# A change to a kernel

A Trainium2 kernel in raw Bass. Each change is traced through the code before it is run; then its result is given, and at the end why.

## The inputs

From the reference program:

~~~python
kernel_name = 'mk_decoder_postln_d1_seqx_r8_eb2bc0'
~~~

The reference program's inputs, by name, type and shape:

~~~text
x: float32 [2, 256, 512]
ctx_4096: float32 [2, 512, 512]
L0_attn_w_attn: float32 [512, 1536]
L0_attn_b_attn: float32 [1536]
L0_attn_w_proj: float32 [512, 512]
L0_attn_b_proj: float32 [512]
L0_xattn_Wq: float32 [512, 4096]
L0_xattn_Wk: float32 [512, 1024]
L0_xattn_Wv: float32 [512, 1024]
L0_xattn_Wo: float32 [4096, 512]
L0_xattn_q_norm_w: float32 [128]
L0_xattn_k_norm_w: float32 [128]
L0_ffn_up: float32 [16, 32, 128]
L0_ffn_down: float32 [16, 128, 32]
L0_ffn_perm: int32 [512]
~~~

## The kernel

This version passes the check below. Parts that the changes do not touch are left out, as marked.

~~~python
from contextlib import ExitStack
import concourse.bass as bass
from concourse import mybir
P = 128
ALU = mybir.AluOpType
ACT = mybir.ActivationFunctionType
AX = mybir.AxisListType
F32 = mybir.dt.float32
F32R = mybir.dt.float32r
I32 = mybir.dt.int32
B, S, D = 2, 256, 512
TOK = B * S
# ... lines 13 to 15 left out
CT = C // P
# ... lines 17 to 36 left out
class Tensors:
    def __init__(self, nc, ctx):
        self.nc, self.ctx = nc, ctx
    def sb(self, name, shape, dt=F32):
        return self.ctx.enter_context(self.nc.sbuf_tensor(name, shape, dt))
    def sem(self, name):
        return self.ctx.enter_context(self.nc.semaphore(name))
HB = SA_HEADS * B
PER_TILE = P // SA_DIM
LT = S // P
ROWS = B * (CT + LT)
# ... lines 48 to 52 left out
def order_of_work():
# ... lines 54 to 57 left out
    def copy_keys(n, g):
        if (n, g) not in copied and n < ROWS:
# ... lines 60 to 155 left out
    order += [("WH", 2), ("WL", 0), ("WL", 1), ("WH", 3)]
    parts(1)
    for j in range(UT):
        order.append(("XS", j))
        parts(1)
        if j == 0:
            order += [("QM", (1, 1)), ("WL", 2), ("WL", 3)]
        order.append(("XM", j))
        if j > 0:
            order.append(("XI", j - 1))
        order.append(("XE", j))
    parts(1)
    order.append(("XI", UT - 1))
    parts(max(0, ROWS * PARTS - q))
    parts(4)
    order += [("XS", UT), ("XS", UT + 1)]
    parts(1)
    assert q == ROWS * PARTS + 5
    return order
def self_attention_and_keys(nc, d, k):
    with ExitStack() as ctx:
        t = Tensors(nc, ctx)
        xT_hi, xT_lo = k.x1_hi, k.x1_lo
        w_raw = k.wq_raw
        w_hi = t.sb("w_hi", [P, 4, KT, D], F32R)
        w_lo = t.sb("w_lo", [P, 4, KT, D], F32R)
        qT, kT_even, kT_odd, bias, s_sb, pT, cT_hi, cT_lo = k.of_first_stage
        SLOT = (0, 1, 2, 3, 0, 1, 2)
        ON_VECTOR, ON_POOL = (0, 1, 2, 4, 6, 8), (3, 5, 7)
        padded = [v[:].rearrange("p t (g e) -> p t g e", e=2 * SA_DIM) for v in (k.q_sq, k.q)]
        NCOLS = 3 * KT + 2
        col_rows = t.sb("col_rows", [NCOLS, P])
        cols = t.sb("cols", [P, NCOLS])
        nw = t.sb("nw", [P, 1])
        even = t.sb("even", [P, 1])
        odd = t.sb("odd", [P, 1])
        even_bias = t.sb("even_bias", [P, KT])
        minus_half = k.minus_half
        c_raw, rel = k.k_raw0[:, 0:D], k.k_raw0[:, D:D + S]
        proj_bias = pT[:, 0, 0:2, :].rearrange("p i t -> p (i t)")[:, 0:D]
        nm = t.sb("nm_self", [P, 2, QUAD, 2])
        rsum = t.sb("rsum_self", [P, 2, QUAD, 2])
        rinv = t.sb("rinv_self", [P, 2, QUAD, 2])
        stats = t.sb("stats1", [P, TT, 6])
        mv = t.sb("mv1", [P, TT, 2])
        var = t.sb("var1", [P, TT])
        rstd = t.sb("rstd1", [P, TT])
        k_rows = t.sb("k_rows", [P, KVH, HD])
        k_sq = t.sb("k_sq", [P, KVH // 2, HD])
        k_ss = t.sb("k_ss", [P, KVH])
        k_ms = t.sb("k_ms", [P, KVH])
        k_inv = t.sb("k_inv", [P, KVH])
        kT_st = t.sb("kT_st", [P, KVH, P])
        v_st = t.sb("v_st", [P, KVH, HD])
        x, bank, ident = k.x, k.bank, k.ident
        bias_in, proj_bias_in = t.sem("bias_in"), t.sem("proj_bias_in")
        x_in = [t.sem(f"x_in{j}") for j in range(TT)]
        w_in = [t.sem(f"w_in{i}") for i in range(KT)]
        const, mask, zeros = t.sem("const_ready"), t.sem("mask_ready"), t.sem("zeros_ready")
        xt_ps, xt_hi, xt_lo = t.sem("xt_ps"), t.sem("xt_hi"), t.sem("xt_lo")
        w_his, w_los, late_los = t.sem("w_his"), t.sem("w_los"), t.sem("late_los")
        col_ps, col_out, nw_made = t.sem("col_ps"), t.sem("col_out"), t.sem("nw_made")
        qk_ps, q_out, k_out = t.sem("qk_ps"), t.sem("q_out"), t.sem("k_out")
        k_odd_out = t.sem("k_odd_out")
        v_ps, v_out = t.sem("v_ps"), t.sem("v_out")
        bias_made = t.sem("alibi_made")
        s_ps, s_half, s_out = t.sem("s_ps_self"), t.sem("s_half_self"), t.sem("s_out_self")
        p_made, rinv_made, norm_made = t.sem("p_made_self"), t.sem("rinv_made_self"), t.sem("norm_made_self")
        pt_ps, pt_out, o_ps = t.sem("pt_ps_self"), t.sem("pt_out_self"), t.sem("o_ps_self")
        at_hi, at_lo = t.sem("at_hi_self"), t.sem("at_lo_self")
        xb_made = t.sem("xb_made")
        y_ps, y_sum, y_stats, y_mv = t.sem("y_ps1"), t.sem("y_sum1"), t.sem("y_stats1"), t.sem("y_mv1")
        var_made, rstd_made, x1_made = t.sem("var_made1"), t.sem("rstd_made1"), t.sem("x1_made")
        x1t_ps, x1t_hi, x1t_lo = t.sem("x1t_ps"), t.sem("x1t_hi"), t.sem("x1t_lo")
        c_in = t.sem("c_in")
        ct_ps, ct_hi, ct_lo = t.sem("ct_ps"), t.sem("ct_hi"), t.sem("ct_lo")
        g_ps = t.sem("group_ps")
        kg_out, ksq_made, kss_made, kms_made = t.sem("kg_out"), t.sem("ksq_made"), t.sem("kss_made"), t.sem("kms_made")
        kinv_made, knrm_made = t.sem("kinv_made"), t.sem("knrm_made")
        vg_out, vg_late = t.sem("vg_out"), t.sem("vg_late")
# ... lines 236 to 242 stand in the diff
        before = {4: ("V", 0), 7: ("V", 3), 5: ("V", 1), 6: ("V", 2)}
        place, quad, rows_over = {}, 0, {}
        ring_uses = 0
        for what, a in ORDER:
            if what == "S":
                quad = a
            if what == "XT" and quad < NQ - 1:
                place[what, a] = 0, ("E", quad)
                rows_over[quad + 1] = a
                continue
            if what in ("T", "PV", "CT", "KT", "XT", "QT"):
                at = RING[ring_uses % 2]
                ring_uses += 1
            elif what == "Y" and a[1] == 0 or what == "part" and a[1] % 2 == 0 and a[0] < ROWS:
                at = GROUPS[sum(1 for e in place if e[0] in ("Y", "part")) % 2]
            else:
                continue
            place[what, a] = at, before[at]
            before[at] = what, a
        def bank_of(what, a):
            if what == "part":
                a = (a[0], a[1] - a[1] % 2)
            elif what == "Y":
                a = (a, 0)
            return place[what, a][0]
        def tokens(j):
            return slice(j * P, (j + 1) * P)
        def half_keys(p):
            return slice(p * HALF, (p + 1) * HALF)
        def first_tile(j):
            g, tt = j // 2, j % 2
            return g, tt, slice(tt * GRP + g, tt * GRP + g + 1)
        def rows_of(n):
            b, j = (n % B, n // B) if n < B * CT else ((n - B * CT) // LT, CT + (n - B * CT) % LT)
            return b * KTL + j
        def split_of(p, i):
            if p < 7:
                return w_hi[:, SLOT[p], i, :], w_lo[:, SLOT[p], i, :]
            return k.wq_hi[:, i, :], k.wq_lo[:, i, :]
        @block.sync
        def _(sp):
            def load_weights(p):
                name, g = (("w_attn", 0), ("w_attn", 1), ("w_attn", 2), ("Wk", 0), ("Wk", 1), ("Wv", 0), ("Wv", 1),
                           ("w_proj", 0), ("Wq", 0), ("Wq", 1))[p]
                for i in range(KT):
                    if p > 0 and p - 1 in ON_VECTOR:
                        sp.wait_ge(w_los, KT * ON_VECTOR.index(p - 1) + i + 1)
                    elif p > 0:
                        sp.wait_ge(late_los, KT * ON_POOL.index(p - 1) + i + 1)
                    sp.dma_start(w_raw[:, i, :], d[name][i * P:(i + 1) * P, g * D:(g + 1) * D]).then_inc(w_in[i], 16)
            def load_context(n):
                if n >= 1:
                    sp.wait_ge(ct_ps, n)
                sp.dma_start(c_raw, d["ctx"][n % 2, n // 2 * P:(n // 2 + 1) * P, :]).then_inc(c_in, 16)
            for i in range(TT):
                sp.dma_start(x[:, i, :], d["x"].rearrange("b s d -> (b s) d")[tokens(i), :]).then_inc(x_in[i], 16)
            load_weights(0)
            sp.dma_start(col_rows[0:3 * KT, :], d["b_attn"].rearrange("(m p) -> m p", p=P)).then_inc(bias_in, 16)
            sp.dma_start(col_rows[3 * KT:3 * KT + 1, :], d["q_norm"].rearrange("(a n) -> a n", a=1)).then_inc(bias_in, 16)
            sp.dma_start(col_rows[3 * KT + 1:NCOLS, :], d["k_norm"].rearrange("(a n) -> a n", a=1)).then_inc(bias_in, 16)
            load_weights(1)
            sp.dma_start(proj_bias, d["b_proj"].rearrange("(a n) -> a n", a=1).to_broadcast([P, D])).then_inc(proj_bias_in, 16)
            load_weights(2)
            load_context(0)
            for p in range(3, 7):
                load_weights(p)
            load_context(1)
            v_view = k.v_dram.rearrange("h p (n e) -> p h n e", e=HD)
            k_view = k.kT_dram.rearrange("h p (n e) -> p h n e", e=P)
            for n in range(ROWS):
                if n + 2 < B * CT:
                    load_context(n + 2)
                if n == 1:
                    load_weights(7)
                if n == 4:
                    load_weights(8)
                if n == B * CT + LT - 1:
                    load_weights(9)
                if n == B * CT + LT:
                    sp.wait_ge(k_store, 16 * n)
# ... lines 323 to 327 left out
                sp.wait_ge(vg_out, n + 1)
                sp.wait_ge(vg_late, n + 1)
                sp.dma_start(v_view[:, :, rows_of(n), :], v_st[:]).then_inc(v_store, 16)
                sp.wait_ge(kt_out, 2 * n + 2)
                sp.dma_start(k_view[:, :, rows_of(n), :], kT_st[:]).then_inc(k_store, 16)
        @block.gpsimd
        def _(pool):
# ... lines 335 to 372 left out
            for what, a in ORDER:
# ... lines 374 to 381 left out
                elif what == "part":
                    n, r = a
                    if r in (3, 5) and n < ROWS:
# ... lines 385 to 407 left out
        @block.scalar
        def _(act):
# ... lines 410 to 428 left out
            def keys_transposed(n, g):
# ... lines 430 to 432 left out
                nc.scalar.activation(kT_st[:, GH * g:GH * (g + 1), :].rearrange("p h e -> p (h e)"),
                                     bank[:, bank_of("KT", (n, g)), :], ACT.Copy, scale=nw[:]).then_inc(kt_out, 1)
            def part(n, r):
                if r == 0 and n >= 1:
# ... lines 437 to 439 left out
                    nc.scalar.activation(v_st[:, GH:KVH, :].rearrange("p h e -> p (h e)"),
                                         bank[:, bank_of("part", (n - 1, 6)), :], ACT.Copy).then_inc(vg_late, 1)
# ... lines 442 to 533 left out
        @block.vector
        def _(dve):
# ... lines 536 to 575 left out
            def take_values(n):
# ... lines 577 to 579 left out
                nc.vector.tensor_copy(v_st[:, 0:GH, :].rearrange("p h e -> p (h e)"),
                                      bank[:, bank_of("part", (n, 4)), :]).then_inc(vg_out, 1)
            def part(n, r):
                if n == ROWS:
# ... lines 584 to 687 left out
        @block.tensor
        def _(pe):
            def drained(what, a):
# ... lines 691 to 701 left out
                elif held == "KT":
                    pe.wait_ge(kt_out, 2 * i[0] + i[1] + 1)
# ... lines 704 to 711 left out
                elif i[1] == 4:
                    pe.wait_ge(vg_out, i[0] + 1)
                else:
                    pe.wait_ge(vg_late, i[0] + 1)
# ... lines 716 to 794 left out
            def part(n, r):
                if n == ROWS:
                    return
                if r % 2 == 0:
                    drained("part", (n, r))
                    if n == 0 and 3 + r // 2 in ON_POOL:
                        pe.wait_ge(late_los, KT * (ON_POOL.index(3 + r // 2) + 1))
                    elif n == 0:
                        pe.wait_ge(w_los, KT * (ON_VECTOR.index(3 + r // 2) + 1))
                if n < B * CT:
                    if r == 0:
                        pe.wait_ge(ct_lo, n + 1)
                    rows_hi, rows_lo = cT_hi[:, n % 2, :, :], cT_lo[:, n % 2, :, :]
                else:
                    if r == 0:
                        pe.wait_ge(x1t_lo, n - B * CT + 1)
                    w = tokens(n - B * CT)
                    rows_hi, rows_lo = xT_hi[:, :, w], xT_lo[:, :, w]
                slot = SLOT[3 + r // 2]
                for i in range(2 * (r % 2), 2 * (r % 2) + 2):
                    last = three_passes(nc, bank[:, bank_of("part", (n, r)), :], rows_hi[:, i, :], rows_lo[:, i, :],
                                        w_hi[:, slot, i, :], w_lo[:, slot, i, :], i == 0, i == KT - 1)
                if r % 2:
                    last.then_inc(g_ps, 1)
            for what, a in ORDER:
                if what == "V":
                    values(a)
                elif what == "S":
                    scores(a)
                elif what == "T":
                    transposes(*a)
                elif what == "PV":
                    weigh_values(a)
                elif what == "CT":
                    context_transposes(a)
                elif what == "KT":
                    key_transposes(*a)
                elif what == "part":
                    part(*a)
                elif what == "Y":
                    j, half = a
                    if half == 0:
                        pe.wait_ge(late_los, 3 * KT)
                        pe.wait_ge(at_lo, KT * (j // LT + 1))
                        drained("Y", a)
                    for i in (2 * half, 2 * half + 1):
                        last = three_passes(nc, bank[:, bank_of("Y", j), :], xT_hi[:, i, tokens(j)], xT_lo[:, i, tokens(j)],
                                            k.wq_hi[:, i, :], k.wq_lo[:, i, :], i == 0, i == KT - 1)
                    if half:
                        last.then_inc(y_ps, 1)
                elif what == "XT":
                    pe.wait_ge(x1_made, a + 1)
                    drained("XT", a)
                    for i in range(KT):
                        last = nc.tensor.transpose(bank[:, bank_of("XT", a), tokens(i)], x[:, a, i * P:(i + 1) * P], ident[:])
                    last.then_inc(x1t_ps, 1)
                elif what == "Q":
                    pe.wait_ge(x1t_lo, a + 1)
                    if a == 0:
                        pe.wait_ge(s_out, QUAD * NQ)
                        pe.wait_ge(w_los, 6 * KT)
                    for i in range(KT):
                        last = three_passes(nc, bank[:, a, :], xT_hi[:, i, tokens(a)], xT_lo[:, i, tokens(a)],
                                            k.wq_hi[:, i, :], k.wq_lo[:, i, :], i == 0, i == KT - 1)
                    last.then_inc(q_ps, 1)
                elif what == "QT":
                    pe.wait_ge(q_rows_out, a + 1)
                    drained("QT", a)
                    for g in range(GRP):
                        last = nc.tensor.transpose(bank[:, bank_of("QT", a), tokens(g)], k.q[:, a, g * HD:(g + 1) * HD], ident[:])
                    last.then_inc(k.ring_full, 1)
                elif what == "XS":
                    g, tt, _ = first_tile(a)
                    if a == 0:
                        pe.wait_ge(k.ring_out, 2)
                        pe.wait_ge(k.k_split, 2)
                        pe.wait_ge(ss_part, 4 * GRP)
                    elif a >= 2:
                        pe.wait_ge(k.exp_made, a - 1)
                    for a_hi, k_part, start, stop in ((k.qT_hi, k.k_hi, True, False), (k.qT_hi, k.k_lo, False, False),
                                                      (k.qT_lo, k.k_hi, False, True)):
                        for p in range(2):
# ... lines 877 to 882 stand in the diff
RING = 3
FILLERS = ((("W", 2), ("QT", 2), ("QT", 3), ("W", 3)),
           (("Q", 0), None, None, ("Q", 1)),
           (("Q", 2), ("QT", 0), ("QT", 1), ("W", 0)),
           (("Q", 3), None, None, ("W", 1)))
FIRST_FILLERS = ((("Q", 0), ("QT", 2), ("QT", 3), ("Q", 1)),
                 (("Q", 2), None, None, None),
                 (("Q", 3), ("QT", 0), ("QT", 1), ("W", 0)),
                 (None, None, None, ("W", 1)))
LAST_FILLERS = ((("W", 2), ("QT", 2), ("QT", 3), None),
                (("W", 3), None, None, None),
                (None, None, None, ("W", 0)),
                (("WA", 1), None, None, ("WB", 1)))
class Turn:
    BEFORE = 2
    EACH = UNITS * KTL + 2 * TT + TT
    def __init__(self, i, first=False, more=True, ahead=True):
        self.i, self.first, self.more, self.ahead = i, first, more, ahead
        begin, shift = (self.BEFORE, 0) if first else (self.BEFORE - 2 + self.EACH * i, self.BEFORE - 2)
        shift = self.BEFORE if first else shift
        self.use, self.bank = {}, {}
        n = 0
        for s in range(UNITS):
            for what, a in self.tensor_order(s):
                if what in ("T", "Q", "QT", "W"):
                    self.use[s, what, a] = begin + n
                    self.bank[s, what, a] = 4 + (shift + n) % RING
                    n += 1
        self.end = begin + n
        self.pieces = 2 + 4 * PIECE * i - (0 if more else PIECE)
    def fillers(self, s):
        kept = []
        for f in (FIRST_FILLERS if self.first else FILLERS if self.more else LAST_FILLERS)[s]:
            from_before = s == 0 and f is not None and f[0] == "W"
            of_next = f is not None and (f[0] == "Q" or s == 2 and f[0] == "QT")
            kept.append(None if from_before and self.first or of_next and not self.more else f)
        return kept
    def scored(self, s):
        return self.more or s < UNITS - 1
    def tensor_order(self, s):
        f = self.fillers(s)
        order = [("T", 0), ("S", 0), ("T", 1), f[0], f[1], ("T", 2), ("O", 0), ("S", 1), ("T", 3), ("O", 1),
                 ("S", 2), ("T", 4), ("O", 2), ("S", 3), ("T", 5), ("O", 3), f[2], f[3], ("O", 4), ("O", 5)]
        if not self.scored(s):
            order.append(order.pop(-3))
        return [e for e in order if e is not None and (e[0] != "S" or self.scored(s))]
    def scalar_order(self, s):
        f = self.fillers(s)
        order = [("T", 0), ("T", 1), ("E", 0), f[0], f[1], ("T", 2), ("T", 3), ("E", 1), ("T", 4), ("E", 2),
                 ("T", 5), ("E", 3), f[2], f[3], ("O", 0)]
        return [e for e in order if e is not None and (e[0] != "E" or self.scored(s))]
    def vector_order(self, s):
        f = self.fillers(s)
        order = [("T", 0), ("M", 0), ("T", 1), ("I", 0), f[0], f[1], ("T", 2), ("M", 1), ("T", 3), ("M", 2), ("I", 1),
                 ("T", 4), ("M", 3), ("I", 2), ("T", 5), ("I", 3), f[2], f[3], ("O", 0)]
        if not self.scored(s):
            order.append(order.pop(-2))
        return [e for e in order if e is not None and (e[0] not in "MI" or self.scored(s))]
assert Turn.EACH % RING == 0
def cross_attention(nc, d, k):
    with ExitStack() as ctx:
        t = Tensors(nc, ctx)
        k_raw = (k.k_raw0, t.sb("xk_raw1", [P, KEYS]))
        v_hi = t.sb("xv_hi", [P, B, KEYS], F32R)
        v_lo = t.sb("xv_lo", [P, B, KEYS], F32R)
        wq_raw, wq_hi, wq_lo = k.wq_raw, k.wq_hi, k.wq_lo
        wo_hi = t.sb("wo_hi", [P, GRP, D], F32R)
        wo_lo = t.sb("wo_lo", [P, GRP, D], F32R)
        q, q_sq, q_ss, q_ms, q_inv, q_rms, minus_half = k.q, k.q_sq, k.q_ss, k.q_ms, k.q_inv, k.q_rms, k.minus_half
        pT_hi = t.sb("pT_hi", [P, KTL, UT * P], F32R)
        pT_lo = t.sb("pT_lo", [P, KTL, UT * P], F32R)
        oT_hi = t.sb("oT_hi", [P, GRP, TOK], F32R)
        oT_lo = t.sb("oT_lo", [P, GRP, TOK], F32R)
        wo_raw = t.sb("wo_raw", [P, GRP, D])
        x, bank, ident = k.x, k.bank, k.ident
        qT_hi, qT_lo, k_hi, k_lo, v_raw = k.qT_hi, k.qT_lo, k.k_hi, k.k_lo, k.v_raw
        prob, mx, nm, rsum, rinv = k.prob, k.mx, k.nm, k.rsum, k.rinv
        k_in, v_in = k.k_in, k.v_in
        wq_in, wo_in = t.sem("wq_in"), t.sem("wo_in")
        piece_hi = t.sem("piece_hi")
        k_split, ring_full, ring_out = k.k_split, k.ring_full, k.ring_out
        v_split, wq_split, wo_split = t.sem("xv_split"), k.wq_split, t.sem("wo_split")
        q_out, qt_his = t.sem("xq_out"), k.qt_his
        ss_part, ms_made = t.sem("ss_part"), t.sem("ms_made")
        first_values_hi = t.sem("first_values_hi")
        flag, begun = k.flag, t.sem("begun")
        inv_made, rms_made = t.sem("inv_made"), t.sem("rms_made")
        s_full, mx_made, nm_made = k.s_full, k.mx_made, k.nm_made
        exp_made, rinv_made, prob_made = k.exp_made, k.rinv_made, k.prob_made
        pt_his = t.sem("pt_his")
        o_full, o_his, o_out = t.sem("o_full"), t.sem("o_his"), t.sem("o_out")
        second_full, second_out = t.sem("second_tile_full"), t.sem("second_tile_out")
        SECOND_BANK = 3
        x_stats, x_mv, var_made, rstd_made, x2_made = t.sem("x_stats"), t.sem("x_mv"), k.var_made, k.rstd_made, k.x2_made
        perm_in, index_made, perm_made, matrix_made = (t.sem("perm_in"), t.sem("index_made"), t.sem("perm_made"),
                                                       k.matrix_made)
# ... lines 979 to 985 stand in the diff
                body(Turn(i))
            body(Turn(KVH - 2, ahead=False))
            body(Turn(KVH - 1, more=False, ahead=False))
        def first_bank(use):
            return 4 + use % RING
        last_use = Turn(KVH - 1, more=False, ahead=False).end
        last_banks = [4 + (last_use + r) % RING for r in range(2)]
        k.last_bank = last_banks[1]
        def tile_of(u, j):
            return 2 * (u % 2) + j // 2, 2 * (u // 2) + j % 2
        def column(u, j):
            g, tt = tile_of(u, j)
            return slice(tt * GRP + g, tt * GRP + g + 1)
        def columns(b):
            return slice(2 * b * GRP, 2 * (b + 1) * GRP)
        @block.sync
        def _(sp):
            wq_view = d["Wq"].rearrange("(k p) (h n) -> h p k n", p=P, n=D)
            wo_view = d["Wo"].rearrange("(h g p) n -> h p g n", p=HD, g=GRP)
            def load_keys(b, i):
                sp.dma_start(k_raw[b][:], k.kT_dram[i, :, b * KEYS:(b + 1) * KEYS]).then_inc(k_in[b], 16)
            def load_values(b, i):
                sp.dma_start(v_raw[:, b, :], k.v_dram[i, :, b * KEYS:(b + 1) * KEYS]).then_inc(v_in[b], 16)
            def load_wq(i):
                sp.dma_start(wq_raw[:], wq_view[i, :, :, :]).then_inc(wq_in, 16)
            def load_wo(i):
                sp.dma_start(wo_raw[:], wo_view[i, :, :, :]).then_inc(wo_in, 16)
            sp.wait_ge(k.v_store, 16 * ROWS)
            sp.wait_ge(k.k_store, 16 * ROWS)
            load_keys(1, 0)
            load_values(1, 0)
            load_wo(0)
            sp.wait_ge(k_split, 2)
            load_keys(0, 1)
            sp.wait_ge(v_split, 2)
            load_values(0, 1)
            sp.wait_ge(k_split, 4)
            load_keys(1, 1)
            sp.wait_ge(wq_split, PIECE)
            load_wq(2)
            def this_head(i):
                sp.wait_ge(v_split, PIECE * i + 4)
                load_values(1, i + 1)
                sp.wait_ge(wo_split, PIECE * i + PIECE)
                load_wo(i + 1)
            def next_head(i):
                sp.wait_ge(k_split, PIECE * i + 6)
                load_keys(0, i + 2)
                sp.wait_ge(v_split, PIECE * i + 6)
                load_values(0, i + 2)
                sp.wait_ge(k_split, PIECE * i + 8)
                load_keys(1, i + 2)
            with sp.Fori(0, KVH - 3) as i:
                this_head(i)
                next_head(i)
                sp.wait_ge(wq_split, PIECE * i + 2 * PIECE)
                load_wq(i + 3)
            this_head(KVH - 3)
            next_head(KVH - 3)
            this_head(KVH - 2)
            sp.wait_ge(wq_split, PIECE * (KVH - 1))
            sp.dma_start(perm_row_i, d["perm"].rearrange("(a n) -> a n", a=1).to_broadcast([P, D])).then_inc(perm_in, 16)
            sp.dma_start(perm_cols_i, d["perm"].rearrange("(k p) -> p k", p=P), allow_slow_non_contiguous=True)\
                .then_inc(perm_in, 16)
        @block.gpsimd
        def _(pool):
            awaited = pool.alloc_register("awaited")
            def wait_alone(sem, value):
                if not isinstance(value, int):
                    pool.reg_mov(awaited, value)
                    value = awaited
                pool.wait_ge(begun, 1)
                pool.wait_ge(sem, value)
            def split(hi, lo, raw, count, done):
                nc.gpsimd.tensor_scalar(hi, raw, 1.0, 1.0, ALU.mult, ALU.mult).then_inc(piece_hi, 1)
                pool.wait_ge(piece_hi, count + 1)
                nc.gpsimd.tensor_tensor(lo, raw, f32(hi), ALU.subtract).then_inc(done, 1)
            def keys(b, piece, i, count):
                w = slice(piece * HALF, (piece + 1) * HALF)
                wait_alone(k_in[b], 16 * i + 16)
# ... lines 1066 to 1157 left out
        @block.scalar
# ... lines 1159 to 1201 left out
        @block.vector
# ... lines 1203 to 1306 left out
        @block.tensor
# ... lines 1308 to 1424 left out
        feed_forward(nc, d, k, block)
def feed_forward(nc, d, k, block):
    with ExitStack() as ctx:
        t = Tensors(nc, ctx)
# ... lines 1429 to 1442 left out
        x, bank, ident, gather, scatter = k.x, k.bank, k.ident, k.gather, k.scatter
# ... lines 1444 to 1469 left out
        @block.sync
# ... lines 1471 to 1483 left out
        @block.gpsimd
# ... lines 1485 to 1503 left out
        @block.scalar
# ... lines 1505 to 1537 left out
        @block.vector
# ... lines 1539 to 1604 left out
        @block.tensor
# ... lines 1606 to 1688 left out
            down_products(0)
            up_products(3)
            down_products(1)
            down_products(2)
            residual(0)
            residual(1)
            down_products(3)
            residual(2)
            pe.wait_ge(k.matrix_made, 2 * KT)
            for j in range(2):
                for i in range(KT - 1):
                    scatter_group(i, j)
            for j in range(2):
                scatter_group(KT - 1, j)
            for i in range(KT):
                scatter_group(i, 2)
            for half in range(2):
                residual(TT - 1, half)
                for i in range(KT):
                    scatter_group(i, TT - 1, half)
class Kept:
    pass
def handed_on(nc, k, ctx):
    t = Tensors(nc, ctx)
    with ExitStack() as early:
        first = Tensors(nc, early)
        k.of_first_stage = (first.sb("qT", [P, KT, TOK]), first.sb("kT_even", [P, KT, TOK]),
                            first.sb("kT_odd", [P, KT, TOK]), first.sb("alibi", [P, QUAD, S]),
                            first.sb("s_self", [P, 2, QUAD, 3 * P]), first.sb("pT_self", [P, 2, QUAD, 3 * P]),
                            first.sb("cT_hi", [P, 2, KT, P], F32R), first.sb("cT_lo", [P, 2, KT, P], F32R))
    k.qT_hi = t.sb("qT_hi", [P, GRP, TOK], F32R)
    k.qT_lo = t.sb("qT_lo", [P, GRP, TOK], F32R)
    k.k_hi = t.sb("xk_hi", [P, B, KEYS], F32R)
    k.k_lo = t.sb("xk_lo", [P, B, KEYS], F32R)
    k.prob = t.sb("prob", [P, 2 * UT, KEYS])
    k.v_raw = t.sb("xv_raw", [P, B, KEYS])
    k.mx = t.sb("x_mx", [P, 2 * UT])
    k.nm = t.sb("x_nm", [P, 2 * UT])
    k.rsum = t.sb("x_rsum", [P, 2 * UT])
    k.rinv = t.sb("x_rinv", [P, 2 * UT])
    t.sb("rest_of_first_stage", [P, 4 * KT * P - B * KEYS - 8 * UT])
    k.v_in = [t.sem("xv_in0"), t.sem("xv_in1")]
    k.ring_full, k.ring_out, k.qt_his = t.sem("ring_full"), t.sem("ring_out"), t.sem("qt_his")
    k.k_split, k.first_hi = t.sem("xk_split"), t.sem("first_keys_hi")
    k.first_ms, k.first_inv, k.first_rms = t.sem("first_ms"), t.sem("first_inv"), t.sem("first_rms")
    k.wq_split = t.sem("wq_split")
    k.s_full, k.mx_made, k.nm_made = t.sem("s_full"), t.sem("x_mx_made"), t.sem("x_nm_made")
    k.exp_made, k.rinv_made, k.prob_made = t.sem("exp_made"), t.sem("x_rinv_made"), t.sem("prob_made")
def build(nc, d):
    with ExitStack() as ctx:
        t = Tensors(nc, ctx)
        k = Kept()
        k.x = t.sb("x_rows", [P, TT, D])
        k.x1_hi = t.sb("x1_hi", [P, KT, TOK], F32R)
        k.x1_lo = t.sb("x1_lo", [P, KT, TOK], F32R)
        k.wq_raw = t.sb("wq_raw", [P, KT, D])
        k.wq_hi = t.sb("wq_hi", [P, KT, D], F32R)
        k.wq_lo = t.sb("wq_lo", [P, KT, D], F32R)
        k.q = t.sb("q_rows", [P, TT, D])
        k.q_sq = t.sb("q_sq", [P, TT, D])
        k.k_raw0 = t.sb("xk_raw0", [P, KEYS])
        k.k_in = [t.sem("xk_in0"), t.sem("xk_in1")]
        k.k_store, k.v_store = t.sem("k_store"), t.sem("v_store")
        k.q_ss = t.sb("q_ss", [P, TT * GRP])
        k.q_ms = t.sb("q_ms", [P, TT * GRP])
        k.q_inv = t.sb("q_inv", [P, TT * GRP])
        k.q_rms = t.sb("q_rms", [P, TT * GRP])
        k.minus_half = t.sb("minus_half", [P, TT * GRP])
        k.stats = t.sb("stats", [P, TT, 6])
        k.mv = t.sb("mv", [P, 2, TT, 2])
        k.var = t.sb("var", [P, 2 * TT])
        k.rstd = t.sb("rstd", [P, 2 * TT])
        k.gather = k.wq_hi
        k.scatter = k.wq_lo
        k.ident = t.sb("ident", [P, P])
        k.flag = t.sb("flag", [P, 1])
        k.warm, k.warm_done = t.sb("gelu_warm", [P, 1]), t.sem("gelu_warm_done")
        k.bank = ctx.enter_context(nc.psum_tensor("bank", [P, 8, 512], F32))
        k.kT_dram = nc.dram_tensor("kT_by_head", [KVH, HD, B * KEYS], F32, kind="Internal").ap()
        k.v_dram = nc.dram_tensor("v_by_head", [KVH, P, B * KEYS], F32, kind="Internal").ap()
# ... lines 1769 to 1778 stand in the diff
        "up": "L0_ffn_up", "down": "L0_ffn_down", "perm": "L0_ffn_perm"}
def kernel(**inputs):
    import numpy as np
    import concourse.bacc as bacc
    from concourse.bass_utils import run_bass_kernel_spmd
    nc = bacc.Bacc("TRN2", target_bir_lowering=False, num_devices=1)
    arrays, d = {}, {}
    for name, given in _INS.items():
        a = np.ascontiguousarray(inputs[given])
        arrays[f"in_{name}"] = a
        d[name] = nc.dram_tensor(f"in_{name}", a.shape, mybir.dt.from_np(a.dtype), kind="ExternalInput").ap()
    d["out"] = nc.dram_tensor("out", (B, S, D), F32, kind="ExternalOutput").ap()
    build(nc, d)
    return run_bass_kernel_spmd(nc, [arrays], core_ids=[0]).results[0]["out"]
~~~

## The check

Each version is built for the chip and then run in the instruction-level simulator with its race detector on. The run must end, and the outputs must be finite and agree with the reference within bounds. A version can fail by a data race, a semaphore race, a deadlock, NaN or inf, wrong values, a read of memory that it has not written, or a refusal by the build. The simulator fills memory that was never written with NaN and refuses most reads of bytes that still belong to an earlier tile.

## Change 1, to the kernel above

~~~diff
--- before.py
+++ after.py
@@ -236,7 +236,7 @@
         kt_ps, kt_out = t.sem("kt_ps"), t.sem("kt_out")
         q_ps, q_rows_out, ss_part = t.sem("q_ps_cross"), t.sem("q_rows_out"), t.sem("ss_part1")
         k_store, v_store = k.k_store, k.v_store
-        block = ctx.enter_context(nc.Block())
+        block = k.block
         ORDER = order_of_work()
         GH = KVH // 2
         RING, GROUPS = (4, 7), (5, 6)
@@ -877,6 +877,9 @@
                             last = nc.tensor.matmul(bank[:, 2 * (a % 2) + p, 0:HALF], a_hi[:, g, tokens(tt)],
                                                     k_part[:, 0, half_keys(p)], start=start, stop=stop)
                     last.then_inc(k.s_full, 1)
+            pe.wait_ge(vg_out, ROWS)
+            pe.wait_ge(vg_late, ROWS)
+            pe.wait_ge(kt_out, 2 * ROWS)
 UNITS = 2 * B
 TILES = UNITS * UT
 PIECE = 4
@@ -979,7 +982,7 @@
         perm_row_i, perm_row, index_row = wq_raw[:, 0, :].bitcast(I32), wq_raw[:, 1, :], wq_raw[:, 2, :]
         perm_cols_i, perm_cols = wq_raw[:, 3, 0:KT].bitcast(I32), wq_raw[:, 3, KT:2 * KT]
         index_col = wq_raw[:, 3, 2 * KT:3 * KT]
-        block = ctx.enter_context(nc.Block())
+        block = k.block
         def turns(eng, body):
             body(Turn(0, first=True))
             with eng.Fori(1, KVH - 2) as i:
@@ -1769,10 +1772,11 @@
         k.var_made, k.rstd_made, k.x2_made = t.sem("x2_var"), t.sem("x2_rstd"), t.sem("x2_made")
         k.matrix_made = t.sem("matrix_made")
         k.x2t_ps, k.x2t_hi, k.x2t_lo = t.sem("x2t_ps"), t.sem("x2t_hi"), t.sem("x2t_lo")
-        with ExitStack() as both:
-            handed_on(nc, k, both)
-            self_attention_and_keys(nc, d, k)
-            cross_attention(nc, d, k)
+        with nc.Block() as k.block:
+            with ExitStack() as both:
+                handed_on(nc, k, both)
+                self_attention_and_keys(nc, d, k)
+                cross_attention(nc, d, k)
 _INS = {"x": "x", "ctx": "ctx_4096", "w_attn": "L0_attn_w_attn", "b_attn": "L0_attn_b_attn",
         "w_proj": "L0_attn_w_proj", "b_proj": "L0_attn_b_proj", "Wq": "L0_xattn_Wq", "Wk": "L0_xattn_Wk",
         "Wv": "L0_xattn_Wv", "Wo": "L0_xattn_Wo", "q_norm": "L0_xattn_q_norm_w", "k_norm": "L0_xattn_k_norm_w",
~~~

### Trace

1. Hunks in order.
- Hunk 1: stage one takes `k.block` instead of entering its own `nc.Block()`.
- Hunk 2: three waits end the stage-one tensor program: `vg_out` at ROWS, `vg_late` at ROWS, `kt_out` at 2*ROWS.
- Hunk 3: `cross_attention` takes `k.block`; `feed_forward` receives it as before.
- Hunk 4: one `nc.Block()` surrounds `handed_on` and both stages. The boundary between stages goes. Touched through lifetime: all stage-one SBUF tensors and semaphores of `ctx`, the stage-two tensors that take the same space, and the eight PSUM banks.

2. Is `k.block` set before use? `with nc.Block() as k.block` binds the attribute before `handed_on`. Both stages read it inside. Registering an engine function twice on one block is already the pattern of `feed_forward(nc, d, k, block)`, whose `@block.sync` follows the one in `cross_attention`. Name and use close.

3. Can the new PE waits be met? Each row n in 0..ROWS-1 gives one `vg_out` through `take_values(n)`, with `.then_inc(vg_out, 1)`. Row n gives one `vg_late` in the scalar `part(n + 1, 0)`, whose guard is `r == 0 and n >= 1`. For the last row that is `part(ROWS, 0)`. `order_of_work` asserts `q == ROWS * PARTS + 5`, so parts with n = ROWS do exist and r = 0 is among them. `kt_out` rises once per (n, g), two per row: 2*ROWS in all. The sync program already waits for `vg_out, n + 1`, `vg_late, n + 1` and `kt_out, 2 * n + 2` up to n = ROWS-1, so the final values are exactly those of the new waits. The producers need only PE work issued before the waits. No cycle.

4. PSUM. Does stage two write a bank that a stage-one reader still holds? Group banks 5 and 6 hold parts read by `take_values` and `vg_late`; the `vg_late` read of row ROWS-1 is the last value read. Ring banks 4 and 7 hold KT transposes read for `kt_out`. PE waits for all of these before its stage-two program, which uses `4 + (shift + n) % RING`, that is 4, 5, 6. The key copies out of the group banks precede the key transposes, whose consumers raise `kt_out`. The transposes of queries go through `k.ring_full` / `k.ring_out`, handed on. Scores in banks 0 to 3 use `k.s_full` and `k.exp_made`, also handed on. The three waits cover what the dropped boundary covered for the printed last part and key-transpose readers.

5. SBUF: sync writes. Stage-two tensors start where `w_hi` stood: `xk_raw1`, then `xv_hi`, `xv_lo`, `wo_hi`, and so on. The first stage-two writes from sync are `load_keys(1, 0)`, `load_values(1, 0)` and `load_wo(0)`. Before them stand `sp.wait_ge(k.v_store, 16 * ROWS)` and `sp.wait_ge(k.k_store, 16 * ROWS)`. The Trainium skill's DMA page says that only the full increment proves that the data landed, and that DMAs through one engine are unordered. Could a partial count pass? ROWS stores of 16 each total exactly 16*ROWS, so the wait needs every increment. Every store waited for `vg_out`, `vg_late` and `kt_out`, so every projection matmul that reads `w_hi`, `w_lo` is complete and `k_rows`, `kT_st`, `v_st` are consumed. `xk_raw1` and `wo_raw` are safe.

6. SBUF: compute writes. `keys(b, ...)` begins with `wait_alone(k_in[b], 16 * i + 16)`; for b = 1 that descends from step 5. `wo_hi` and `wo_lo` need `wo_raw`, also from step 5. `pT_hi`, `pT_lo`, `oT_hi`, `oT_lo` follow stage-two matmuls or transposes that come after PE's new waits.

7. The open place is batch 0 of the values. `load_values(1, 0)` is in stage two but `load_values(0, 0)` is not printed there, so its load belongs to the omitted lines near `sp.wait_ge(k_store, 16 * n)`, before the last two rows. Could `xv_hi` batch 0 be written while PE reads `w_hi`? By the bound `4 * KT * P - B * KEYS - 8 * UT`, KEYS is below 1024, so `xv_hi` batch 0 starts inside the first 4 KiB, in slot 0. Slot 0 serves r = 2, 3 of a part. If Vector writes it, its program order puts `take_values(ROWS - 1)` first, which reads r = 4, 5 and so follows r = 3. If Scalar writes it, its last `vg_late` read follows r = 6, 7. For Pool the order depends on the omitted lines; `wait_alone` adds `pool.wait_ge(begun, 1)`, whose increment is also omitted. The `xv_lo` write for the same batch falls near slot 1, read by r = 4, 5, with the same dependence. This stays possible and is not shown.

8. Weights and rows kept across: `k.wq_raw` and `k.wq_hi`. Stage-one queries read `k.wq_hi` for "Q", then `k.q` through "QT"; their handoffs (`wq_split`, `q`) are semaphores in `k` or on the same PE program. `load_wq(2)` waits for `wq_split, PIECE`. Some of the aliases inside `handed_on` were already crossed while stage one ran and do not depend on the removed boundary alone: `load_values(0, 0)` already had to respect its own.

9. Semaphores. The stage-one semaphores leave `ctx` while the common block is open. Would an exit clear race with pending waits, such as PE's three? `feed_forward` opens `with ExitStack() as ctx` and `Tensors(nc, ctx)`, and closes it inside an open block in the version that passes. If leaving a semaphore context put a clear at that place, that version would already contain clears unordered with waits. If numbers were reused without a clear, stage two would have begun on old counts, unless the removed block end reset them. The remaining risk is that such a reset or a reused number relied on the boundary. The printed lines do not show one, and the Trainium skill gives 256 semaphores per core, of which some are reserved, more than the names here need if none is reused.

10. The end of the common block: `k.block` now closes after `both`, so SBUF is released before the final barrier. Nothing is allocated after it. No new access follows.

11. Weighing. The waits are reachable, PSUM reads are drained, and the DMA writes are ordered by the full store counts. The riskiest new access is the first write of batch-0 values over `w_hi`, which only omitted lines could settle; for the rest of the reused region the two store waits of step 5 and PE's new waits of step 6 close the question. Second is semaphore reuse without the boundary. Neither is established, so the forecast is a pass with considerable doubt.

Verdict before the run: it passes the check (chance of passing: 52 in 100).

### Result

The version passed the check. It also gave the right result on a Trainium2 chip.

## Why change 1 passed

A near version failed with a data race:

~~~text
PsumBankConflict: PSUM bank conflict (core 0): PE WRITE(bank) and the earlier Activation READ(bank) both use PSUM bank 6, partitions 0-31, and nothing orders them: the earlier instruction is Activation instruction #303 and engine PE is only synchronized with Activation instructions through #302.
Prior Instruction I-1417 : ACT Activation wait:S[v_store]>=176 out=[dt.float32@v_st_set+512:[[1024, 128], [1, 512]]] in=[dt.float32@bank_set+3072:[[4096, 128], [1, 512]], 0, 1, 0] func=ActivationFunctionType.Copy  update:S[vg_late]++1
[cut]
~~~

From that version to this one:

~~~diff
--- before.py
+++ after.py
@@ -878,4 +878,7 @@
                                                     k_part[:, 0, half_keys(p)], start=start, stop=stop)
                     last.then_inc(k.s_full, 1)
+            pe.wait_ge(vg_out, ROWS)
+            pe.wait_ge(vg_late, ROWS)
+            pe.wait_ge(kt_out, 2 * ROWS)
 UNITS = 2 * B
 TILES = UNITS * UT
~~~

The easiest break is in PSUM. With one shared block, nothing stands between the stages, and PE can start the second stage's writes to banks 4, 5 and 6 (`4 + (shift + n) % RING`) while stage-one readers are still busy.

The near version lacked only the three waits at the end of the tensor program. Its message pairs a PE write to bank 6 with Activation #303, a copy into `v_st` that raises `vg_late` and waits for `v_store` at 176 = 16 * 11. This is the read of `bank_of("part", (n - 1, 6))`, and very likely the last row's, with ROWS = 12. PE was ordered with Activation only through #302.

`pe.wait_ge(vg_late, ROWS)` makes PE wait for exactly that increment, which is attached to the read. The rule comes from the message and the Trainium skill's PSUM page: two engines on one bank and quadrant must be ordered.

The wait can be met. The order ends with five parts of row ROWS, and the scalar `part(ROWS, 0)` supplies the last `vg_late`. In the earlier passing kernel PE had no such waits. There, the separate `nc.Block()` of each stage very likely kept the two apart.

`vg_out` and `kt_out` guard the last value read in Vector and the last key-transpose reads in the same way. Omitting either alone was not run.

The trace in hindsight. The forecast was right. Step 4 decided it: the final `vg_late` wait covers the last group-bank read, and step 3 shows that it can be met.

Step 5, "Every store waited for `vg_out`, `vg_late` and `kt_out`": the value store waits for the first two, and only the key store of that row waits for `kt_out, 2 * n + 2`. Waiting for both store semaphores keeps the conclusion.

Step 8, "(`wq_split`, `q`) are semaphores in `k`": `k.q` is an SBUF tensor, and `q_ps` and `q_rows_out` are stage-one semaphores.

Steps 6, 7 and 8 rested partly on left-out lines, and step 9 on a guess about the builder. The pass settles the batch-0 value writes of step 7 and the semaphore doubt of step 9 for the checker. The chip run shows only a right result.

To carry over. When two stages' blocks are merged into one, check that each engine that reuses a PSUM bank is ordered after the last reader from the earlier stage, for example by a wait for that reader's own increment, and that the final count waited for is reached.
